# A change to a kernel

A Trainium2 kernel in Tile. Each change is traced through the code before it is run; then its result is given, and at the end why.

## The inputs

From the reference program:

~~~python
kernel_name = 'mk_seq_postln_d1_jaxref_r2_72dee5'
_drawn_inputs = setup_inputs
def setup_inputs(seed: int=0):
    np.random.seed(seed)
    _w = jnp.asarray
    def _L0_attn_setup():
        import jax, jax.numpy as jnp
        import numpy as np
        D_MODEL = 512
        NUM_HEADS = 16
        B, S = (1, 2048)
        key = jax.random.key(seed)
        kx, kq, kk, kv, ko = jax.random.split(key, 5)
        std = (1.0 / D_MODEL) ** 0.5
        def trunc(k):
            return std * jax.random.truncated_normal(k, -3.0, 3.0, (D_MODEL, D_MODEL), dtype=jnp.float32)
        return {'x': jax.random.normal(kx, (B, S, D_MODEL), dtype=jnp.float32), 'W_Q': trunc(kq), 'W_K': trunc(kk), 'W_V': trunc(kv), 'W_O': trunc(ko)}
    _L0_attn_in = _L0_attn_setup()
    def _L0_ffn_setup():
        import jax, jax.numpy as jnp
        import numpy as np
        B, S, D, E = (2, 1024, 512, 8)
        key = jax.random.key(seed)
        ks = jax.random.split(key, 5)
        x = jax.random.normal(ks[0], (B, S, D), dtype=jnp.float32)
        router_w = jax.random.normal(ks[1], (E, D), dtype=jnp.float32) * 0.02
        router_b = jnp.zeros((E,), dtype=jnp.float32)
        expert_w = jax.random.normal(ks[2], (E, D, D), dtype=jnp.float32) * 0.02
        expert_b = jnp.zeros((E, D), dtype=jnp.float32)
        return {'x': x, 'router_w': router_w, 'router_b': router_b, 'expert_w': expert_w, 'expert_b': expert_b}
    _L0_ffn_in = _L0_ffn_setup()
    _d = {'L0_attn_x': _L0_attn_in['x'], 'L0_attn_W_Q': _L0_attn_in['W_Q'], 'L0_attn_W_K': _L0_attn_in['W_K'], 'L0_attn_W_V': _L0_attn_in['W_V'], 'L0_attn_W_O': _L0_attn_in['W_O'], 'L0_ffn_router_w': _L0_ffn_in['router_w'], 'L0_ffn_router_b': _L0_ffn_in['router_b'], 'L0_ffn_expert_w': _L0_ffn_in['expert_w'], 'L0_ffn_expert_b': _L0_ffn_in['expert_b']}
    _x0 = _d['L0_attn_x']
    _d['L0_attn_x'] = jax.random.normal(jax.random.fold_in(jax.random.key(seed), 1), (8, 1024, 512), dtype=_x0.dtype)
    del _x0
    return _d
def setup_inputs(seed=0):
    import zlib
    import numpy as np
    out = dict(_drawn_inputs(seed))
    spreads = {'L0_ffn_router_b': (0.0, 0.1), 'L0_ffn_expert_b': (0.0, 0.347)}
    factors = {}
    for name, (base, spread) in spreads.items():
        noise = np.random.default_rng([zlib.crc32(name.encode()), seed]).standard_normal(out[name].shape)
        drawn = base * np.exp(spread * noise) if base else spread * noise
        out[name] = jnp.asarray(drawn.astype(out[name].dtype))
    for name, factor in factors.items():
        out[name] = (out[name] * factor).astype(out[name].dtype)
    return out
~~~

## The kernel

This version passes the check below.

~~~python
import math
from contextlib import ExitStack
import concourse.bass as bass
import concourse.tile as tile
from concourse import mybir
from concourse._compat import with_exitstack
from concourse.masks import make_identity
F32 = mybir.dt.float32
BF16 = mybir.dt.bfloat16
I32 = mybir.dt.int32
AF = mybir.ActivationFunctionType
ALU = mybir.AluOpType
AX = mybir.AxisListType
PSUM = bass.MemoryType.PSUM
DRAM = bass.MemoryType.DRAM
P = 128
HD = 32
NSEG = 2
EPS = 1e-5
MASKED = -1e30
ROW = 128
@with_exitstack
def attn_moe_kernel(ctx: ExitStack, tc: tile.TileContext, x, xT, wqT, wkT, wvT, woT, rwT, rb, ewT, eb, out):
    nc = tc.nc
    B, S, D = x.shape
    E = rwT.shape[1]
    NH = D // HD
    NK = D // P
    HG = P // HD
    NQT = S // P
    TT = B * NQT
    TSEG = TT // NSEG
    SEG = TSEG * P
    BSEG = B // NSEG
    NTILE = (SEG + E * (P - 1)) // P
    NTOK = B * S
    scale = 1.0 / math.sqrt(HD)
    const = ctx.enter_context(tc.tile_pool(name="const", bufs=1))
    dram = ctx.enter_context(tc.tile_pool(name="dram", bufs=1, space=DRAM))
    ps_s = ctx.enter_context(tc.tile_pool(name="ps_s", bufs=3, space=PSUM))
    ps_1 = ctx.enter_context(tc.tile_pool(name="ps_1", bufs=1, space=PSUM))
    ps_v = ctx.enter_context(tc.tile_pool(name="ps_v", bufs=1, space=PSUM))
    def bank(name):
        return ps_1.tile([P, 512], F32, tag="bank", name=name)
    ident = const.tile([P, P], F32, name="ident")
    make_identity(nc, ident)
    ident_b = const.tile([P, P], BF16, name="ident_b")
    make_identity(nc, ident_b)
    before = const.tile([P, P], F32, name="before")
    nc.gpsimd.memset(before, 1.0)
    nc.gpsimd.affine_select(
        out=before, in_=before, compare_op=ALU.is_gt, fill=0.0, base=0,
        pattern=[[1, P]], channel_multiplier=-1,
    )
    ones = const.tile([P, P], F32, name="ones")
    nc.gpsimd.memset(ones, 1.0)
    eps = const.tile([P, 1], F32, name="eps")
    nc.gpsimd.memset(eps, EPS)
    rev_i = const.tile([P, E], I32, name="rev_i")
    nc.gpsimd.iota(rev_i, pattern=[[-1, E]], base=E, channel_multiplier=0)
    rev = const.tile([P, E], F32, name="rev")
    nc.vector.tensor_copy(rev, rev_i)
    first_i = const.tile([P, NTILE], I32, name="first_i")
    nc.gpsimd.iota(first_i, pattern=[[P, NTILE]], base=0, channel_multiplier=0)
    first = const.tile([P, NTILE], F32, name="first")
    nc.vector.tensor_copy(first, first_i)
    tok_i = const.tile([P, TT], I32, name="tok_i")
    nc.gpsimd.iota(tok_i, pattern=[[P, TT]], base=0, channel_multiplier=1)
    tok = const.tile([P, TT], F32, name="tok")
    nc.vector.tensor_copy(tok, tok_i)
    empty_i = const.tile([P, NTILE], I32, name="empty_i")
    nc.gpsimd.iota(empty_i, pattern=[[1, NTILE]], base=NTOK, channel_multiplier=NTILE)
    empty = const.tile([P, NTILE, 2], F32, name="empty")
    nc.gpsimd.memset(empty, 0.0)
    nc.vector.tensor_copy(empty[:, :, 0], empty_i)
    rw_sb = const.tile([P, NK, E], F32, name="rw_sb")
    nc.scalar.dma_start(out=rw_sb, in_=rwT.rearrange("(k p) e -> p k e", p=P))
    rb_sb = const.tile([P, E], F32, name="rb_sb")
    nc.scalar.dma_start(out=rb_sb, in_=rb.to_broadcast([P, E]))
    logits = const.tile([P, TT, E], F32, name="logits")
    big = const.tile([P, E, NK, D], F32, name="big")
    x1_seg = [dram.tile([SEG, D], F32, name=f"x1_{s}", tag=f"x1_{s}") for s in range(NSEG)]
    slots = [dram.tile([NTILE * P, ROW], F32, name=f"slots_{s}", tag=f"slots_{s}") for s in range(NSEG)]
    records = [t.rearrange("(j p) c -> p j c", p=P)[:, :, 0:2] for t in slots]
    for s in range(NSEG):
        nc.scalar.dma_start(out=records[s], in_=empty)
    route_p = ctx.enter_context(tc.tile_pool(name="route", bufs=1))
    rec = [None] * NSEG
    gat = [None] * NSEG
    sca = [None] * NSEG
    exp_of = [None] * NSEG
    def tile3(name, shape, dt=F32):
        return route_p.tile(shape, dt, tag=name, name=name)
    def route(s):
        v = {}
        sh, sht = [P, TSEG, E], [P, NTILE, E]
        lg = logits[:, s * TSEG : (s + 1) * TSEG, :]
        def weights():
            v["top"] = top = tile3("r_top", [P, TSEG])
            nc.vector.tensor_reduce(top, lg, AX.X, ALU.max)
            v["pr"] = pr = tile3("r_pr", sh)
            nc.vector.tensor_tensor(pr, lg, top.unsqueeze(2).to_broadcast(sh), ALU.subtract)
            nc.scalar.activation(pr, pr, AF.Exp)
        def records_of_tokens():
            top, pr = v["top"], v["pr"]
            den = tile3("r_den", [P, TSEG])
            nc.vector.tensor_reduce(den, pr, AX.X, ALU.add)
            nc.vector.reciprocal(den, den)
            nc.vector.tensor_tensor(pr, pr, den.unsqueeze(2).to_broadcast(sh), ALU.mult)
            v["token"] = token = tile3(f"r_token{s}", [P, 2 * TSEG + ROW - 2])
            nc.vector.memset(token[:, 2 * TSEG :], 0.0)
            token2 = token[:, : 2 * TSEG].rearrange("p (t c) -> p t c", c=2)
            nc.vector.tensor_copy(token2[:, :, 0], tok[:, s * TSEG : (s + 1) * TSEG])
            nc.vector.tensor_reduce(top, pr, AX.X, ALU.max)
            nc.vector.tensor_copy(token2[:, :, 1], top)
        def one_hot():
            top, pr = v["top"], v["pr"]
            oh = tile3("r_oh", sh)
            nc.vector.tensor_tensor(oh, pr, top.unsqueeze(2).to_broadcast(sh), ALU.is_equal)
            nc.vector.tensor_tensor(oh, oh, rev.unsqueeze(1).to_broadcast(sh), ALU.mult)
            nc.vector.tensor_reduce(top, oh, AX.X, ALU.max)
            v["hot"] = hot = tile3("r_hot", sh)
            nc.vector.tensor_tensor(
                hot, rev.unsqueeze(1).to_broadcast(sh), top.unsqueeze(2).to_broadcast(sh), ALU.is_equal
            )
        def ranks():
            n = TSEG * E
            hot2 = v["hot"].rearrange("p t e -> p (t e)")
            ps = bank(f"rank_ps_{s}")
            nc.tensor.matmul(ps[:, :n], lhsT=before, rhs=hot2, start=True, stop=True)
            nc.tensor.matmul(ps[:, n : 2 * n], lhsT=ones, rhs=hot2, start=True, stop=True)
            both = tile3("r_both", [P, 2, TSEG, E])
            nc.vector.tensor_copy(both.rearrange("p a t e -> p (a t e)"), ps[:, : 2 * n])
            v["rank"], v["each"] = both[:, 0], both[:, 1]
        def running_sums():
            run = [tile3("r_run0", sh), tile3("r_run1", sh)]
            src, step, i = v["each"], 1, 0
            while step < TSEG:
                dst = run[i % 2]
                nc.vector.tensor_copy(dst[:, :step, :], src[:, :step, :])
                nc.vector.tensor_tensor(
                    dst[:, step:, :], src[:, step:, :], src[:, : TSEG - step, :], ALU.add
                )
                src, step, i = dst, step * 2, i + 1
            v["src"] = src
        def ends():
            cnt_i = tile3("r_cnt_i", [P, E], I32)
            nc.vector.tensor_scalar_add(cnt_i, v["src"][:, TSEG - 1, :], float(P - 1))
            nc.vector.tensor_scalar(
                cnt_i, cnt_i, 7, 7, ALU.logical_shift_right, ALU.logical_shift_left
            )
            cnt = tile3("r_cnt", [P, E])
            nc.vector.tensor_copy(cnt, cnt_i)
            v["end"] = end = tile3("r_end", [P, E])
            nc.vector.tensor_copy(end, cnt)
            for e in range(1, E):
                nc.vector.tensor_tensor(end[:, e : e + 1], end[:, e : e + 1], end[:, e - 1 : e], ALU.add)
            v["base"] = base = tile3("r_base", [P, E])
            nc.vector.tensor_tensor(base, end, cnt, ALU.subtract)
        def slot_of_each():
            pos = tile3("r_pos3", sh)
            nc.vector.tensor_tensor(pos, v["src"], v["each"], ALU.subtract)
            nc.vector.tensor_tensor(pos, pos, v["rank"], ALU.add)
            nc.vector.tensor_tensor(pos, pos, v["base"].unsqueeze(1).to_broadcast(sh), ALU.add)
            nc.vector.tensor_tensor(pos, pos, v["hot"], ALU.mult)
            slot = tile3("r_slot", [P, TSEG])
            nc.vector.tensor_reduce(slot, pos, AX.X, ALU.add)
            v["slot_i"] = slot_i = tile3(f"r_slot_i{s}", [P, TSEG], I32)
            nc.vector.tensor_copy(slot_i, slot)
        def scatter(t0):
            for t in range(t0, t0 + 2):
                nc.gpsimd.indirect_dma_start(
                    out=slots[s][:, :],
                    out_offset=bass.IndirectOffsetOnAxis(ap=v["slot_i"][:, t : t + 1], axis=0),
                    in_=v["token"][:, 2 * t : 2 * t + ROW],
                    in_offset=None,
                    bounds_check=P * NTILE - 1,
                    oob_is_err=True,
                )
        def experts_of_tiles():
            past = tile3("r_past", sht)
            nc.vector.tensor_tensor(
                past, first.unsqueeze(2).to_broadcast(sht), v["end"].unsqueeze(1).to_broadcast(sht), ALU.is_ge
            )
            ex = tile3("r_ex", [P, NTILE])
            nc.vector.tensor_reduce(ex, past, AX.X, ALU.add)
            exp_of[s] = tile3(f"r_ex_i{s}", [P, NTILE], I32)
            nc.vector.tensor_scalar_min(exp_of[s], ex, float(E - 1))
        def fetch_records():
            rec[s] = tile3(f"r_rec{s}", [P, NTILE, 2])
            nc.sync.dma_start(out=rec[s], in_=records[s])
        def rows():
            sca[s] = tile3(f"r_sca{s}", [P, NTILE], I32)
            nc.vector.tensor_copy(sca[s], rec[s][:, :, 0])
            gat[s] = tile3(f"r_gat{s}", [P, NTILE], I32)
            nc.vector.tensor_scalar(
                gat[s], rec[s][:, :, 0], -float(s * SEG), float(SEG - 1), ALU.add, ALU.min
            )
        def wait():
            pass
        return (
            [weights, wait, records_of_tokens, one_hot, ranks, running_sums, ends, slot_of_each]
            + [lambda t0=t0: scatter(t0) for t0 in range(0, TSEG, 2)]
            + [experts_of_tiles, wait, wait, wait, fetch_records, wait, wait, wait, rows]
        )
    AHEAD = 4
    class experts:
        def __init__(self, st):
            pool = lambda name, bufs: st.enter_context(tc.tile_pool(name=name, bufs=bufs))
            self.gp, self.fp, bp = pool("gather", AHEAD + 3), pool("ffn", 3), pool("bias", 1)
            eb_sb = bp.tile([E, D], F32, name="eb_sb")
            nc.sync.dma_start(out=eb_sb, in_=eb.rearrange("a (e o) -> (a e) o", e=E))
            eb_parts = bp.tile([E, 3, D], BF16, name="eb_parts")
            self.bias = bp.tile([3, E, D], BF16, name="bias")
            self.ones = bp.tile([3, P], BF16, name="bias_ones")
            nc.vector.memset(self.ones, 1.0)
            for i in range(3):
                nc.vector.tensor_copy(eb_parts[:, i], eb_sb)
                if i < 2:
                    nc.vector.tensor_tensor(eb_sb, eb_sb, eb_parts[:, i], ALU.subtract)
                nc.sync.dma_start(out=self.bias[i : i + 1], in_=eb_parts[:, i])
            self.got, self.turned, self.y, self.normed = {}, {}, {}, {}
        def step(self, todo, i):
            if i == 0:
                for a in range(AHEAD):
                    self.fetch(*todo[a])
                self.turn(*todo[0])
            if i + AHEAD < len(todo):
                self.fetch(*todo[i + AHEAD])
            if i + 1 < len(todo):
                self.turn(*todo[i + 1])
            if i < len(todo):
                self.times(*todo[i])
            if i:
                self.store(*todo[i - 1])
            if i < len(todo):
                self.norm(*todo[i])
        def fetch(self, s, j):
            g = self.gp.tile([P, D], F32, tag="g", name=f"g_{s}_{j}")
            nc.gpsimd.indirect_dma_start(
                out=g,
                out_offset=None,
                in_=x1_seg[s][:, :],
                in_offset=bass.IndirectOffsetOnAxis(ap=gat[s][:, j : j + 1], axis=0),
                bounds_check=SEG - 1,
                oob_is_err=True,
            )
            e = nc.values_load(
                exp_of[s][0:1, j : j + 1],
                engines=[mybir.EngineType.PE],
                min_val=0,
                max_val=E - 1,
                skip_runtime_bounds_check_because="a count of at most E, cut to E - 1",
            )
            self.got[s, j] = g, e
        def turn(self, s, j):
            g, _ = self.got[s, j]
            t_ps = bank(f"gT_ps_{s}_{j}")
            for k in range(NK):
                nc.tensor.transpose(t_ps[:, k * P : (k + 1) * P], g[:, k * P : (k + 1) * P], ident)
            gT = self.fp.tile([P, NK, P], F32, tag="gT", name=f"gT_{s}_{j}")
            nc.scalar.copy(gT.rearrange("p k t -> p (k t)"), t_ps)
            self.turned[s, j] = gT
        def times(self, s, j):
            _, e = self.got[s, j]
            gT = self.turned.pop((s, j))
            self.y[s, j] = y_ps = ps_s.tile([P, 2, 512], F32, tag="s", name=f"y_{s}_{j}")[:, 0]
            nc.tensor.matmul(
                y_ps, lhsT=self.ones, rhs=self.bias[:, bass.ds(e, 1), :].rearrange("p a o -> p (a o)"),
                start=True, stop=False,
            )
            for k in range(NK):
                nc.tensor.matmul(
                    y_ps, lhsT=gT[:, k, :],
                    rhs=big[:, bass.ds(e, 1), k, :].rearrange("p a o -> p (a o)"),
                    start=False, stop=(k == NK - 1),
                )
        def norm(self, s, j):
            (g, _), y_ps = self.got.pop((s, j)), self.y.pop((s, j))
            h = self.fp.tile([P, D], F32, tag="y", name=f"yh_{s}_{j}")
            nc.vector.scalar_tensor_tensor(h, y_ps, rec[s][:, j, 1:2], g, ALU.mult, ALU.add)
            stats = self.fp.tile([P, 6], F32, tag="stats", name=f"ystats_{s}_{j}")
            nc.vector.bn_stats(stats, h)
            mv = self.fp.tile([P, 2], F32, tag="mv", name=f"ymv_{s}_{j}")
            nc.vector.bn_aggr(mv, stats)
            rstd = self.fp.tile([P, 1], F32, tag="rstd", name=f"yrstd_{s}_{j}")
            nc.scalar.activation(rstd, mv[:, 1:2], AF.Sqrt, bias=eps)
            self.normed[s, j] = h, mv, rstd
        def store(self, s, j):
            h, mv, rstd = self.normed.pop((s, j))
            nc.vector.reciprocal(rstd, rstd)
            nc.vector.tensor_scalar(h, h, mv[:, 0:1], rstd, ALU.subtract, ALU.mult)
            nc.gpsimd.indirect_dma_start(
                out=out,
                out_offset=bass.IndirectOffsetOnAxis(ap=sca[s][:, j : j + 1], axis=0),
                in_=h,
                in_offset=None,
                bounds_check=NTOK - 1,
                oob_is_err=False,
            )
    def attention():
        with ExitStack() as st:
            pool = lambda name, bufs: st.enter_context(tc.tile_pool(name=name, bufs=bufs))
            wp, hp, cp, work, small = pool("w", 1), pool("h", 5), pool("ctx", 6), pool("work", 1), pool("small", 4)
            NRAW = 7
            st2 = ExitStack()
            pool2 = lambda name, bufs: st2.enter_context(tc.tile_pool(name=name, bufs=bufs))
            vp, prob, raw = pool2("v", 1), pool2("prob", 4), pool2("raw", NRAW)
            NG = NH // HG
            NC = S // 512
            NP = B * NG
            HALF = NQT // 2
            w_sb = {name: big[:, i] for i, name in enumerate(("wq", "wk", "wv"))}
            w_sb["wo"] = wp.tile([P, NK, D], F32, name="wo")
            ewT_todo = list(range(E))
            def load_expert(i):
                ewT_todo.remove(i)
                nc.sync.dma_start(out=big[:, i], in_=ewT[i].rearrange("(k p) o -> p k o", p=P))
            ones_b = const.tile([P, P], BF16, name="ones_b")
            nc.gpsimd.memset(ones_b, 1.0)
            wide_mask = const.tile([P, 640], BF16, name="wide_mask")
            nc.gpsimd.memset(wide_mask, 0.0)
            nc.gpsimd.affine_select(
                out=wide_mask[:, 512:], in_=wide_mask[:, 512:], compare_op=ALU.is_ge, fill=-MASKED,
                base=0, pattern=[[-1, P]], channel_multiplier=1,
            )
            parts = const.tile([P, NQT, HG, HD], BF16, name="parts")
            nc.gpsimd.memset(parts, 0.0)
            rwx = const.tile([P, NK, HD], F32, name="rwx")
            nc.gpsimd.memset(rwx, 0.0)
            rwc = const.tile([P, NK, HD], F32, name="rwc")
            nc.gpsimd.memset(rwc, 0.0)
            power = const.tile([P, HALF], F32, name="power")
            nc.gpsimd.memset(power, -0.5)
            fold = const.tile([P, E], F32, name="fold")
            nc.vector.tensor_tensor(fold, ident[:, 0:E], ident[:, HD : HD + E], ALU.add)
            for k in range(2, NK):
                nc.vector.tensor_tensor(fold, fold, ident[:, k * HD : k * HD + E], ALU.add)
            xT_sb, Q, K, V, H, MV, ctxT, mT = {}, {}, {}, {}, {}, {}, {}, {}
            def load_w(name, w, k0=0, k1=NK):
                nc.sync.dma_start(
                    out=w_sb[name][:, k0:k1], in_=w.rearrange("(k p) o -> p k o", p=P)[:, k0:k1]
                )
            def load_x(b, c, k0=0, k1=NK):
                xT_sb[b, c] = big[:, 3 + c]
                nc.sync.dma_start(
                    out=xT_sb[b, c][:, k0:k1],
                    in_=xT[b].rearrange("(k p) s -> p k s", p=P)[:, k0:k1, c * 512 : c * 512 + 512],
                )
            def halves(name, mm, after, get=bank):
                cell = {}
                def first():
                    cell["ps"] = get(name)
                    for k in range(NK // 2):
                        mm(cell["ps"], k)
                def second():
                    for k in range(NK // 2, NK):
                        mm(cell["ps"], k)
                    after(cell["ps"])
                return first, second
            def project_qk(n, c, name, get=bank):
                b, g = divmod(n, NG)
                dst = Q if name == "wq" else K
                if c == 0:
                    at = 2 * (name == "wk")
                    dst[n] = big[:, 5 + n % 3, at : at + 2, :].rearrange("p k t -> p (k t)")
                cols = slice(c * 512, c * 512 + 512)
                def mm(ps, k):
                    nc.tensor.matmul(
                        ps, lhsT=w_sb[name][:, k, g * P : (g + 1) * P], rhs=xT_sb[b, c][:, k, :],
                        start=(k == 0), stop=(k == NK - 1),
                    )
                def after(ps):
                    if name == "wq":
                        nc.vector.tensor_scalar_mul(dst[n][:, cols], ps, -scale)
                    else:
                        nc.vector.tensor_copy(dst[n][:, cols], ps)
                return halves(f"ps_{name}_{n}_{c}", mm, after, get)
            v_free = list(range(NQT + HALF))
            v_slot = {}
            def project_v(b, i):
                c, o = divmod(i * P, 512)
                def after(ps):
                    v_slot[b, i] = v_free.pop(0)
                    V[b, i] = vp.tile([P, D], F32, tag=f"V{v_slot[b, i]}", name=f"V_{b}_{i}")
                    nc.vector.tensor_copy(V[b, i], ps)
                return halves(
                    f"psv_{b}_{i}",
                    lambda ps, k: nc.tensor.matmul(
                        ps, lhsT=xT_sb[b, c][:, k, o : o + P], rhs=w_sb["wv"][:, k, :],
                        start=(k == 0), stop=(k == NK - 1),
                    ),
                    after,
                )
            def part(qt, c0, c1, at=0, to=0):
                return qt, c0, c1, at, to + c0
            m_units = [[part(2, 0, 384), part(0, 0, 128, 384, 384)], [part(4, 0, 512)]]
            m_units += [[part(4, 512, 640), part(1, 0, 256, 128, 640)]]
            m_units += [[part(5, 0, 384)], [part(5, 384, 768)], [part(6, 0, 448)], [part(6, 448, 896)]]
            m_units += [[part(3, 0, 512)], [part(7, 0, 512)], [part(7, 512, 1024)]]
            assert S == 1024 and sum(c1 - c0 for us in m_units for _, c0, c1, _, _ in us) == P * 36
            NU = len(m_units)
            low, lowA, sums, raws = {}, {}, {}, {}
            rows_todo, rows_at, logged, split = [], {}, {}, {}
            def maxima(n, u):
                if u == 0:
                    low[n] = small.tile([P, NQT, HG], F32, tag="low", name=f"low_{n}")
                    lowA[n] = small.tile([P, NQT, HG], F32, tag="lowA", name=f"lowA_{n}")
                    sums[n] = small.tile([P, NQT, HG], F32, tag="sums", name=f"sums_{n}")
                tiles = [ps_s.tile([P, 2, 512], F32, tag="s", name=f"m_{n}_{u}_{pr}") for pr in range(2)]
                for qt, c0, c1, at, _ in m_units[u]:
                    for h in range(HG):
                        r = slice(h * HD, h * HD + HD)
                        nc.tensor.matmul(
                            tiles[h // 2][:, h % 2, at : at + c1 - c0], lhsT=Q[n][r, qt * P : (qt + 1) * P],
                            rhs=K[n][r, c0:c1], start=True, stop=True,
                        )
                for h in range(HG):
                    if m_units[u][0][1] == 0:
                        raws[n, h] = raw.tile([P, S], F32, tag="raw", name=f"raw_{n}_{u}_{h}")
                    for qt, c0, c1, at, to in m_units[u]:
                        w, last = c1 - c0, c1 == (qt + 1) * P
                        least = low[n] if last else lowA[n]
                        nc.vector.tensor_tensor_reduce(
                            out=raws[n, h][:, to : to + w], in0=tiles[h // 2][:, h % 2, at : at + w],
                            in1=wide_mask[:, 640 - w :] if last else wide_mask[:, :w],
                            scale=1.0, scalar=lowA[n][:, qt, h : h + 1] if c0 else -MASKED,
                            op0=ALU.add, op1=ALU.min, accum_out=least[:, qt, h : h + 1],
                        )
                        if last:
                            rows_todo.append((n, qt, h, raws[n, h], to - c0))
            credit = [0.0]
            def exp_sums(t):
                room = NRAW - (HG if m_units[(t + 1) % NU][0][1] == 0 else 0)
                credit[0] = min(credit[0], 0) + P * 36 * HG / NU
                while rows_todo:
                    held = len({id(r[3]) for r in rows_todo})
                    if credit[0] <= 0 and held <= room:
                        break
                    n, qt, h, a, to = rows_todo.pop(0)
                    w = (qt + 1) * P
                    credit[0] -= w
                    nc.scalar.activation(
                        a[:, to : to + w], a[:, to : to + w], AF.Exp, scale=-1.0, bias=low[n][:, qt, h : h + 1],
                        accum_out=sums[n][:, qt, h : h + 1],
                    )
                    if (qt, h) == (NQT - 1, HG - 1):
                        nc.scalar.activation(sums[n], sums[n], AF.Ln)
                        logged[n] = t
            def split_maxima(n):
                t = sums[n]
                nc.vector.tensor_tensor(t, t, low[n], ALU.subtract)
                nc.vector.tensor_copy(parts[:, :, :, 0], t)
                for i in range(1, 3):
                    nc.vector.tensor_tensor(t, t, parts[:, :, :, i - 1], ALU.subtract)
                    nc.vector.tensor_copy(parts[:, :, :, i], t)
            def turn_maxima(n):
                assert split[n]
                t_ps = ps_1.tile([P, S], BF16, tag="bank", name=f"mT_ps_{n}")
                for qt in range(NQT):
                    nc.tensor.transpose(
                        t_ps[:, qt * P : (qt + 1) * P], parts[:, qt].rearrange("p h d -> p (h d)"), ident_b
                    )
                mT[n] = small.tile([P, S], BF16, tag="mT", bufs=2, name=f"mT_{n}")
                nc.vector.tensor_copy(mT[n], t_ps)
            s_units = [(0, (0,)), (0, (1,)), (0, (2, 3))]
            s_units += [(1, js) for js in ((0,), (6, 7), (1,), (5,), (2,), (3,), (4,))]
            assert len(s_units) == NU
            p_sb, acc = {}, {}
            def blocks(u):
                c, js = s_units[u]
                at = 0
                for j in js:
                    q0 = max(c * 512, j * P)
                    yield j, q0, c * 512 + 512 - q0, at
                    at += c * 512 + 512 - q0
            def exps(n, u):
                c, js = s_units[u]
                tiles = [ps_s.tile([P, 2, 512], F32, tag="s", name=f"s_{n}_{u}_{pr}") for pr in range(2)]
                for j, q0, w, at in blocks(u):
                    for h in range(HG):
                        r = slice(h * HD, h * HD + 3)
                        nc.tensor.matmul(
                            tiles[h // 2][:, h % 2, at : at + w], lhsT=ones_b[r, :], rhs=mT[n][r, q0 : q0 + w],
                            start=True, stop=False,
                        )
                    for h in range(HG):
                        r = slice(h * HD, h * HD + HD)
                        nc.tensor.matmul(
                            tiles[h // 2][:, h % 2, at : at + w], lhsT=K[n][r, j * P : (j + 1) * P],
                            rhs=Q[n][r, q0 : q0 + w], start=False, stop=True,
                        )
                wide = at + w
                for pr in range(2):
                    p = prob.tile([P, 2, 512], F32, tag="p", name=f"p_{n}_{u}_{pr}")
                    nc.scalar.activation(p[:, :, :wide], tiles[pr][:, :, :wide], AF.Exp, scale=-1.0)
                    for j, q0, w, at in blocks(u):
                        if j * P >= c * 512:
                            nc.gpsimd.affine_select(
                                out=p[:, :, at : at + P], in_=p[:, :, at : at + P], compare_op=ALU.is_ge,
                                fill=0.0, base=0, pattern=[[0, 2], [1, P]], channel_multiplier=-1,
                            )
                    p_sb[n, u, pr] = p
            def values(n, u):
                b, g = divmod(n, NG)
                c, js = s_units[u]
                first, last = u in (0, 3), u in (2, NU - 1)
                if first:
                    acc[n] = ps_v.tile([P, 512], F32, tag="pv", name=f"pv_{n}_{c}")
                ps = [p_sb.pop((n, u, pr)) for pr in range(2)]
                for j, q0, w, at in blocks(u):
                    for h in range(HG):
                        ch = (g * HG + h) * HD
                        nc.tensor.matmul(
                            acc[n][h * HD : h * HD + HD, 512 - w :], lhsT=V[b, j][:, ch : ch + HD],
                            rhs=ps[h // 2][:, h % 2, at : at + w], start=first, stop=last and j == js[-1],
                        )
                    if g == NG - 1 and c == NC - 1:
                        v_free.append(v_slot.pop((b, j)))
                if last:
                    if c == 0:
                        ctxT[n] = cp.tile([P, S], F32, tag="ctx", name=f"ctx_{n}")
                    nc.vector.tensor_copy(ctxT[n][:, c * 512 : c * 512 + 512], acc.pop(n))
            def fetch_h(b, qt):
                if (b, qt) not in H and qt < NQT:
                    H[b, qt] = hp.tile([P, D], F32, tag="h", name=f"h_{b}_{qt}")
                    nc.sync.dma_start(out=H[b, qt], in_=x[b, qt * P : (qt + 1) * P, :])
            rstd = {}
            later = []
            def output(b, qt, get=bank):
                def after(o_ps):
                    h = H[b, qt]
                    nc.vector.tensor_tensor(h, o_ps, h, ALU.add)
                    if qt == 0:
                        MV[b] = small.tile([P, NQT, 2], F32, tag="mv", name=f"mv_{b}")
                        rstd[b] = small.tile([P, NQT], F32, tag="rstd", name=f"rstd_{b}")
                    stats = small.tile([P, 6], F32, tag="stats", name=f"stats_{b}_{qt}")
                    nc.vector.bn_stats(stats, h)
                    nc.vector.bn_aggr(MV[b][:, qt, :], stats)
                    q0 = qt - HALF + 1
                    if q0 % HALF == 0:
                        r = rstd[b][:, q0 : qt + 1]
                        nc.vector.tensor_scalar_add(r, MV[b][:, q0 : qt + 1, 1], EPS)
                        nc.gpsimd.tensor_tensor(r, r, power[:, :HALF], ALU.pow)
                        later.extend(lambda q=q: normalize(b, q) for q in range(q0, qt + 1))
                first, second = halves(
                    f"o_{b}_{qt}",
                    lambda ps, k: nc.tensor.matmul(
                        ps, lhsT=ctxT[b * NG + k][:, qt * P : (qt + 1) * P], rhs=w_sb["wo"][:, k, :],
                        start=(k == 0), stop=(k == NK - 1),
                    ),
                    after, get,
                )
                def fetch_and_first():
                    fetch_h(b, qt)
                    fetch_h(b, qt + 1)
                    first()
                return fetch_and_first, second
            def normalize(b, qt):
                h, t = H.pop((b, qt)), b * NQT + qt
                nc.vector.tensor_scalar(
                    h, h, MV[b][:, qt, 0:1], rstd[b][:, qt : qt + 1], ALU.subtract, ALU.mult
                )
                s, ts = divmod(t, TSEG)
                nc.sync.dma_start(out=x1_seg[s][ts * P : (ts + 1) * P, :], in_=h)
                if qt == NQT - 1:
                    later.append(lambda: finish_logits(b))
            def center_router():
                ps = bank("rw_mean")
                for k in range(NK):
                    nc.tensor.matmul(ps[:, :E], lhsT=ones, rhs=rw_sb[:, k, :], start=(k == 0), stop=(k == NK - 1))
                mean = small.tile([P, E], F32, tag="rw_mean", bufs=1, name="rw_mean_sb")
                nc.vector.tensor_scalar_mul(mean, ps[:, :E], 1.0 / D)
                for k in range(NK):
                    nc.vector.tensor_tensor(rwx[:, k, :E], rw_sb[:, k, :], mean, ALU.subtract)
            def router_of_ctx(k):
                cell = {}
                def turn():
                    t_ps = bank(f"woT_ps_{k}")
                    for o in range(NK):
                        nc.tensor.transpose(
                            t_ps[:, o * P : (o + 1) * P], w_sb["wo"][:, k, o * P : (o + 1) * P], ident
                        )
                    cell["t"] = hp.tile([P, D], F32, tag="h", name=f"woT_{k}")
                    nc.vector.tensor_copy(cell["t"], t_ps)
                def times():
                    ps = bank(f"rwc_ps_{k}")
                    for o in range(NK):
                        nc.tensor.matmul(
                            ps[:, :E], lhsT=cell["t"][:, o * P : (o + 1) * P], rhs=rwx[:, o, :E],
                            start=(o == 0), stop=(o == NK - 1),
                        )
                    nc.vector.tensor_copy(rwc[:, k, :E], ps[:, :E])
                return [turn, times]
            L = {}
            def logits_x(b, c, get=bank):
                ps = get(f"lx_{b}_{c}")
                for k in range(NK):
                    nc.tensor.matmul(
                        ps[k * HD : (k + 1) * HD, :], lhsT=rwx[:, k, :], rhs=xT_sb[b, c][:, k, :],
                        start=True, stop=True,
                    )
                L[b, c] = work.tile([P, 512], F32, tag=f"l{c}", name=f"l_{b}_{c}")
                nc.vector.tensor_copy(L[b, c], ps)
            def logits_ctx(b, c, get=bank):
                ps = get(f"lc_{b}_{c}")
                for k in range(NK):
                    nc.tensor.matmul(
                        ps[k * HD : (k + 1) * HD, :], lhsT=rwc[:, k, :],
                        rhs=ctxT[b * NG + k][:, c * 512 : c * 512 + 512], start=True, stop=True,
                    )
                nc.vector.tensor_tensor(L[b, c], ps, L[b, c], ALU.add)
            def turn_logits(b, get=bank):
                ps = get(f"lt_{b}")
                for qt in range(NQT):
                    c, o = divmod(qt * P, 512)
                    nc.tensor.matmul(
                        ps[:, qt * E : (qt + 1) * E], lhsT=L[b, c][:, o : o + P], rhs=fold, start=True, stop=True
                    )
                nc.vector.tensor_copy(
                    logits[:, b * NQT : (b + 1) * NQT, :].rearrange("p t e -> p (t e)"), ps[:, : NQT * E]
                )
            def finish_logits(b):
                a, sh = logits[:, b * NQT : (b + 1) * NQT, :], [P, NQT, E]
                nc.vector.tensor_tensor(a, a, rstd[b].unsqueeze(2).to_broadcast(sh), ALU.mult)
                nc.vector.tensor_tensor(a, a, rb_sb.unsqueeze(1).to_broadcast(sh), ALU.add)
                if (b + 1) % BSEG == 0:
                    pieces.extend(route(b // BSEG))
            LEAD = NU + 3
            FREE = (2, NU - 1)
            pieces = []
            free_at = {(NP - 4, 0): [2], (NP - 3, 8): [0, 1, 3, 4]}
            for i in range(3):
                free_at[NP - 3 + i, NU - 1] = [5 + (NP - 3 + i) % 3]
            def maxima_at(t):
                if t < NP * NU:
                    maxima(*divmod(t, NU))
            def after_maxima(t):
                for n in [n for n in logged if logged[n] < t]:
                    del logged[n]
                    split_maxima(n)
                    split[n] = True
            def run_all(fs):
                for f in fs:
                    f()
            def pair_bank(name):
                return ps_s.tile([P, 2, 512], F32, tag="s", name=name)[:, 0]
            for k in range(NK):
                load_x(0, 0, k, k + 1)
                load_w("wq", wqT, k, k + 1)
            load_w("wk", wkT)
            load_x(0, 1)
            load_w("wv", wvT)
            load_w("wo", woT)
            for c in range(NC):
                for name in ("wq", "wk"):
                    run_all(project_qk(0, c, name, pair_bank))
            fill = [project_qk(1, c, name) for c in range(NC) for name in ("wq", "wk")]
            fill += [project_v(0, i) for i in range(NQT)]
            for t in range(LEAD):
                maxima_at(t)
                if fill:
                    run_all(fill.pop(0))
                exp_sums(t)
                after_maxima(t)
                if t == LEAD - 1:
                    center_router()
            turn_maxima(0)
            for n in range(NP):
                b, g = divmod(n, NG)
                fill = []
                if n + 2 < NP:
                    fill += [project_qk(n + 2, c, name) for c in range(NC) for name in ("wq", "wk")]
                if g < 2:
                    if b:
                        fill += [output(b - 1, qt) for qt in range(g * HALF, (g + 1) * HALF)]
                    else:
                        fill += [router_of_ctx(k) for k in range(g * 2, g * 2 + 2)]
                elif b + 1 < B:
                    fill += [project_v(b + 1, i) for i in range((g - 2) * HALF, (g - 1) * HALF)]
                if n == NP - 1:
                    fill = [()] * HALF + [output(b, qt) for qt in range(HALF)]
                side, end = {}, {}
                if g == 0 and b:
                    side[2] = lambda: logits_ctx(b - 1, 0)
                    end[5] = lambda: logits_ctx(b - 1, 1)
                    end[8] = lambda: turn_logits(b - 1)
                if g == 1:
                    side[2] = lambda: logits_x(b, 0)
                    end[5] = lambda: logits_x(b, 1)
                if n + 1 < NP:
                    side[NU - 1] = lambda: turn_maxima(n + 1)
                for u in range(NU):
                    t = n * NU + u + LEAD
                    maxima_at(t)
                    f = fill.pop(0) if fill and u not in FREE else ()
                    run_all(f[:1])
                    if u in side:
                        side[u]()
                    exps(n, u)
                    exp_sums(t)
                    run_all(f[1:])
                    if n or u:
                        values(*divmod(n * NU + u - 1, NU))
                    if u in end:
                        end[u]()
                    after_maxima(t)
                    if g == 1 and b + 1 < B and u in (2, 5):
                        load_x(b + 1, (2, 5).index(u))
                    if later:
                        later.pop(0)()
                    if pieces:
                        pieces.pop(0)()
                    if (n, u) in free_at:
                        for i in free_at[n, u]:
                            load_expert(i)
                assert not fill or n == NP - 1
            values(NP - 1, NU - 1)
            st2.close()
            moe = experts(st)
            for c in range(NC):
                logits_ctx(B - 1, c, pair_bank)
            for qt in range(HALF, NQT):
                run_all(output(B - 1, qt, pair_bank))
                if later:
                    later.pop(0)()
            turn_logits(B - 1, pair_bank)
            assert not ewT_todo
            todo = [(s, j) for s in range(NSEG) for j in range(NTILE)]
            for i in range(len(todo)):
                assert i + AHEAD != NTILE or not pieces
                moe.step(todo, i)
                for _ in range(2 if i < NQT or i > NTILE - 2 * NQT else 1):
                    if later or pieces:
                        (later or pieces).pop(0)()
            moe.step(todo, len(todo))
    with tc.manual_schedule():
        attention()
def kernel(L0_attn_x, L0_attn_W_Q, L0_attn_W_K, L0_attn_W_V, L0_attn_W_O,
           L0_ffn_router_w, L0_ffn_router_b, L0_ffn_expert_w, L0_ffn_expert_b):
    import numpy as np
    import concourse.bacc as bacc
    from concourse.bass_utils import run_bass_kernel_spmd
    x = np.asarray(L0_attn_x)
    ew = np.asarray(L0_ffn_expert_w)
    arrays = {
        "x": x,
        "xT": x.transpose(0, 2, 1),
        "wqT": np.asarray(L0_attn_W_Q).T,
        "wkT": np.asarray(L0_attn_W_K).T,
        "wvT": np.asarray(L0_attn_W_V).T,
        "woT": np.asarray(L0_attn_W_O).T,
        "rwT": np.asarray(L0_ffn_router_w).T,
        "rb": np.asarray(L0_ffn_router_b).reshape(1, -1),
        "ewT": ew.transpose(0, 2, 1),
        "eb": np.asarray(L0_ffn_expert_b).reshape(1, -1),
    }
    nc = bacc.Bacc("TRN2", target_bir_lowering=False, num_devices=1)
    ins, args = {}, []
    for name, a in arrays.items():
        a = np.ascontiguousarray(a)
        ins[f"in_{name}"] = a
        args.append(nc.dram_tensor(f"in_{name}", a.shape, mybir.dt.from_np(a.dtype), kind="ExternalInput").ap())
    b, s, d = x.shape
    args.append(nc.dram_tensor("out_0", (b * s, d), F32, kind="ExternalOutput").ap())
    with tile.TileContext(nc) as tc:
        attn_moe_kernel(tc, *args)
    r = run_bass_kernel_spmd(nc, [ins], core_ids=[0])
    return r.results[0]["out_0"].reshape(b, s, d)
~~~

## The check

Each version is built for the chip and then run in the instruction-level simulator with its race detector on. The run must end, and the outputs must be finite and agree with the reference within bounds. A version can fail by a data race, a semaphore race, a deadlock, NaN or inf, wrong values, a read of memory that it has not written, or a refusal by the build. The simulator fills memory that was never written with NaN and refuses most reads of bytes that still belong to an earlier tile. Tile gives a tile its slot at its first write; tiles of one tag take their slots in the order in which the code first writes them, while other ready work may be reordered; a deadlock over slots is found when the kernel is built.

## Change 1, to the kernel above

~~~diff
--- before.py
+++ after.py
@@ -627,7 +627,7 @@
                 if (b + 1) % BSEG == 0:
                     pieces.extend(route(b // BSEG))
             LEAD = NU + 3
-            FREE = (2, NU - 1)
+            FREE = (3, 4, NU - 2, NU - 1)
             pieces = []
             free_at = {(NP - 4, 0): [2], (NP - 3, 8): [0, 1, 3, 4]}
             for i in range(3):
@@ -643,6 +643,9 @@
             def run_all(fs):
                 for f in fs:
                     f()
+            def half():
+                if fill:
+                    run_all(fill.pop(0))
             def pair_bank(name):
                 return ps_s.tile([P, 2, 512], F32, tag="s", name=name)[:, 0]
             for k in range(NK):
@@ -679,32 +682,34 @@
                 elif b + 1 < B:
                     fill += [project_v(b + 1, i) for i in range((g - 2) * HALF, (g - 1) * HALF)]
                 if n == NP - 1:
-                    fill = [()] * HALF + [output(b, qt) for qt in range(HALF)]
-                side, end = {}, {}
+                    fill = [((), ())] * HALF + [output(b, qt) for qt in range(HALF)]
+                fill = [[f] if f else [] for fs in fill for f in fs]
+                free = FREE if len(fill) == 2 * NU - len(FREE) else range(len(fill) - NU, NU)
+                if len(fill) <= NU or n == NP - 1:
+                    free = ()
+                end = {}
                 if g == 0 and b:
-                    side[2] = lambda: logits_ctx(b - 1, 0)
-                    end[5] = lambda: logits_ctx(b - 1, 1)
-                    end[8] = lambda: turn_logits(b - 1)
+                    end[2] = lambda: logits_ctx(b - 1, 0)
+                    end[4] = lambda: logits_ctx(b - 1, 1)
+                    end[6] = lambda: turn_logits(b - 1)
                 if g == 1:
-                    side[2] = lambda: logits_x(b, 0)
-                    end[5] = lambda: logits_x(b, 1)
+                    end[1] = lambda: logits_x(b, 0)
+                    end[4] = lambda: logits_x(b, 1)
                 if n + 1 < NP:
-                    side[NU - 1] = lambda: turn_maxima(n + 1)
+                    end[NU - 1] = lambda: turn_maxima(n + 1)
                 for u in range(NU):
                     t = n * NU + u + LEAD
                     maxima_at(t)
-                    f = fill.pop(0) if fill and u not in FREE else ()
-                    run_all(f[:1])
-                    if u in side:
-                        side[u]()
+                    half()
                     exps(n, u)
                     exp_sums(t)
-                    run_all(f[1:])
+                    if u not in free:
+                        half()
                     if n or u:
                         values(*divmod(n * NU + u - 1, NU))
+                    after_maxima(t)
                     if u in end:
                         end[u]()
-                    after_maxima(t)
                     if g == 1 and b + 1 < B and u in (2, 5):
                         load_x(b + 1, (2, 5).index(u))
                     if later:
~~~

### Trace

1. The diff, hunk by hunk.
 - `FREE` becomes `(3, 4, NU - 2, NU - 1)`, so (3, 4, 8, 9) with NU = 10.
 - A new `half()` pops one entry of `fill` and runs it.
 - `fill` is flattened from pairs into single halves. `free` is chosen from its length. The last trip pads with `((), ())`.
 - `side` disappears. `logits_ctx`, `turn_logits`, `logits_x` and `turn_maxima` move to `end` at other units. All of them use the PSUM tag `bank` here.
 - In the unit loop, one `half()` runs before `exps`, a second after it unless `u in free`, and `after_maxima` runs before `end[u]()`.

2. Constants: B = 8, NG = 4, NP = 32, HALF = 4, NC = 2. The pool is `tc.tile_pool(name="ps_1", bufs=1, space=PSUM)` with tag `"bank"`, so the tag has one slot. PSUM is 3 x 2 + 1 + 1 = 8 banks and does not grow.

3. Python scoping. `half` reads `fill` through a closure cell of `attention`, which is reassigned each trip. The comprehension turns a function into `[f]` and `()` into `[]`, so `run_all` gets a list. The warm-up loop still pops whole pairs before any flattening. These close.

4. Counts.
 - For n from 2 to 29, `fill` is 4 projections plus 4 others: 8 pairs, 16 halves. 2 * 10 - 4 = 16, so `free = FREE` and the slots are 10 + 6 = 16.
 - For n = 0 and n = 1 (b = 0, g < 2), it is 4 projections plus 2 of `router_of_ctx`: 6 pairs, 12 halves. `free = range(2, 10)`, and the slots are 10 + 2 = 12.
 - n = 30 has none. n = 31 has 16 halves, with `free = ()`.
 - The assertion `not fill or n == NP - 1` holds everywhere.

5. Does moving `turn_maxima` or the order against `after_maxima` break its assertion? `turn_maxima(n + 1)` now follows `after_maxima(t)` at u = 9, so `split[n + 1]` has had at least as long to be set. `mT` is written before `exps(n + 1, 0)` in the next trip. Closed.

6. Do later reads of overwritten `big` slices stay safe? `load_x(b + 1, 0)` runs at u = 2 of g = 1, after `logits_x(b, 0)` at the end of u = 1 and after projection pairs 0 and 1. `load_x(b + 1, 1)` runs at u = 5. Pairs 2 and 3 read c = 1. In a 16-half trip, pair 3 ends at u = 4. In the 12-half trip it ends with the first `half()` of u = 5, still ahead of the load in the code. Tile orders the write after those reads.

7. The n = 31 outputs. The eight empty halves fill u = 0 to 3, so `output(7, 0)` starts at u = 4. It reads columns below 512 of `ctxT[31]`, which `values(31, 2)` writes during u = 3. Closed by that call.

8. H and V slots. At g = 0, pair 7's first half at u = 8 fetches h 3 and 4, making five tiles against five slots. Normalising starts at u = 9, and the next fetch comes at u = 5 of the next trip. For g = 3, `v_free` pops fall at u = 5, 6, 7 and 9. The first finds the entry freed by `values(n, 3)` at u = 4, and later ones find more. No empty list.

9. Now the one-slot bank. A pair's `first` takes the tile (`cell["ps"] = get(name)`) and writes k = 0, 1. Its `second` writes k = 2, 3 and then copies out. Does another `bank` user come between the two? Take a 16-half trip:
 - u = 0, 1, 2: pairs 0, 1, 2, each whole.
 - u = 3: first of pair 3; u = 4: its second.
 - u = 5, 6, 7: pairs 4, 5, 6 whole.
 - u = 8: first of pair 7; u = 9: its second.
 The bank is open only across the ends of u = 3 and u = 8. The `end` entries sit at 2, 4, 6 (g = 0), at 1, 4 (g = 1) and at 9. None meets an open pair, so these trips close.

10. The 12-half trips need the same table with `free = range(2, 10)`:
 - u = 0, 1: pairs 0, 1 whole.
 - u = 2 first, u = 3 second of pair 2.
 - u = 4 first, u = 5 second of pair 3.
 - u = 6, 7: pair 4; u = 8, 9: pair 5.
 At n = 0, g = 0 and b = 0, so only `end[9]` exists, after pair 5's second member. That closes. (A router pair's `turn` and `times` take separate bank tiles and leave none open anyway.)

11. At n = 1, g = 1, so `end[1]` and `end[4]` exist. `end[1]` meets a closed bank. At u = 4, `half()` runs the first half of pair 3, which is `project_qk(3, 1, "wk")`: it writes k = 0, 1 to the tile `ps_wk_3_1` and leaves it open, since 4 is in `free`. At the end of the same unit, `end[4]` runs `logits_x(0, 1)`, whose `get` is `bank`. Its first matmul needs the slot of tag `bank`.

12. Can that slot be released? `ps_wk_3_1` has accessors still to come: the k = 2, 3 matmuls and the `tensor_copy` into K, all issued by the first `half()` of u = 5. Those matmuls are on TensorE, behind the `logits_x` matmuls in the order written, under `tc.manual_schedule()`. The logits matmul waits for the release, and the release waits for matmuls queued behind it. The Trainium skill states that MATMULs start and complete in program order, so the engine offers no way past. Only a reordering of the second half ahead of the logits could escape, and the manual schedule speaks against that.

13. Forecast. The other moved accesses close. The `bank` slot at n = 1, u = 4 is a cycle fixed by the code order, independent of data, and should be met while the kernel is built, before any value is produced. The expected first failure is a deadlock over the single PSUM slot.

Verdict before the run: it deadlocks (chance of passing: 6 in 100).

### Result

The version deadlocked.

~~~text
DeadlockException: Deadlock detected!
Tile lx_0_1_1247 (needed by I-1248, InstMatmult from kernel.py::599) is waiting for a slot of tag 'bank' of pool 'ps_1' (bufs=1); all of that tag's slots are held by ps_wk_3_1_1211.
If the tiles on a line above must be live at the same time, raise bufs= for their tag or give some of them another tag.
  line 771, in kernel: with tile.TileContext(nc) as tc:
~~~

## Trying a fix

Steps 11 and 12 found this: `lx_0_1_1247` is `logits_x(0, 1)` from `end[4]`, and `ps_wk_3_1_1211` is the half-finished projection holding `bank` of `ps_1`, `bufs=1`. The logits must follow the `half()` that closes pair 3 yet precede `load_x(b + 1, 1)`: the end of unit 5.

~~~diff
--- before.py
+++ after.py
@@ -695,5 +695,5 @@
                 if g == 1:
                     end[1] = lambda: logits_x(b, 0)
-                    end[4] = lambda: logits_x(b, 1)
+                    end[5] = lambda: logits_x(b, 1)
                 if n + 1 < NP:
                     end[NU - 1] = lambda: turn_maxima(n + 1)
~~~

At the end of u = 5 the bank is closed in both tables: pair 3's second half has run at n = 1, pair 4 is whole in 16-half trips. `end[u]()` still precedes the `load_x` that overwrites the slice. The other bank user, `ranks`, falls at n = 18, u = 7, where pair 6 is whole, so it meets no open pair. The remaining risk is a fault beyond this build deadlock, which the recount did not show. Chance of passing: 91 in 100.

The patched version passed the check.

The pass confirms that no slot cycle remains and that the values hold; the patched version was not run on a chip. The patch cures the fault for the check and gives up moving `logits_x(b, 1)`, back at unit 5. The cause's "must follow the `half()` that closes pair 3" is false: at the end of unit 1 every pair begun is closed in both tables and the input is loaded, so `end[1]` is another place.

## Why change 1 failed

The rule comes from the code and the message: a one-slot tag is released only after its tile's last use, and `tc.manual_schedule()` keeps the matmuls in the order written, so under it no other user of the tag may be written between two halves of an open pair. Before the change, `run_all(f[1:])` closed each pair inside its unit before `end[u]()`, and the `side` calls fell at the units in `FREE`, where `f` was `()`.

On a chip. The build stops while the instructions are being ordered, so no program exists and nothing reaches a chip.

The trace in hindsight. The forecast was right, with the real cause. Steps 10 and 11 decided it, and they hold. A sentence of step 1 is false, without effect on the forecast: it says that the four calls "move to `end` at other units", but `turn_maxima` stays at unit `NU - 1` and `logits_ctx(b - 1, 0)` at unit 2, while `logits_ctx(b - 1, 1)`, `turn_logits` and `logits_x(b, 1)` were in `end` already. In step 8, pair 7's first half does not fetch h 3: `output(b - 1, 2)` has fetched it at u = 7, and only h 4 is new. The count of five tiles stands. Step 9 closes its trips without checking `ranks`, which also takes `bank` from `pieces`; the try's recount puts it at n = 18, u = 7, with no pair open. For the check, the pass of the patched version settles the doubts of steps 5 to 8.

To carry over. When paired halves that share a one-slot PSUM tag are spread over several units, tabulate for each distinct trip length which units end with a pair open, and check every other user of that tag against those units.
